# A change to a kernel

A Trainium2 kernel in raw Bass. Each change is traced through the code before it is run; then its result is given, and at the end why.

## The inputs

From the reference program:

~~~python
kernel_name = 'mk_early_fusion_d4_tok_img1024_r4_4bd99d'
~~~

The reference program's inputs, by name, type and shape:

~~~text
x: float32 [32, 3, 96, 96]
txt: float32 [32, 77, 256]
L0_tok_W: float32 [256, 768]
L0_tok_b: float32 [256]
L0_attn_Wq: float32 [256, 256]
L0_attn_bq: float32 [256]
L0_attn_Wk: float32 [256, 256]
L0_attn_bk: float32 [256]
L0_attn_Wv: float32 [256, 256]
L0_attn_bv: float32 [256]
L0_attn_Wo: float32 [256, 256]
L0_attn_bo: float32 [256]
L0_ffn_router_w: float32 [256, 16]
L0_ffn_router_b: float32 [16]
L0_ffn_w_gate: float32 [16, 256, 352]
L0_ffn_w_up: float32 [16, 256, 352]
L0_ffn_w_down: float32 [16, 352, 256]
L0_ffn_sw_gate: float32 [256, 352]
L0_ffn_sw_up: float32 [256, 352]
L0_ffn_sw_down: float32 [352, 256]
L1_attn_f_in_w: float32 [1024, 256]
L1_attn_f_conv_w: float32 [512, 4]
L1_attn_f_conv_b: float32 [512]
L1_attn_f_xproj_w: float32 [48, 512]
L1_attn_f_dt_w: float32 [512, 16]
L1_attn_f_dt_b: float32 [512]
L1_attn_f_A_log: float32 [512, 16]
L1_attn_f_D: float32 [512]
L1_attn_f_out_w: float32 [256, 512]
L1_attn_b_in_w: float32 [1024, 256]
L1_attn_b_conv_w: float32 [512, 4]
L1_attn_b_conv_b: float32 [512]
L1_attn_b_xproj_w: float32 [48, 512]
L1_attn_b_dt_w: float32 [512, 16]
L1_attn_b_dt_b: float32 [512]
L1_attn_b_A_log: float32 [512, 16]
L1_attn_b_D: float32 [512]
L1_attn_b_out_w: float32 [256, 512]
L1_ffn_fast_b: float32 [16, 16]
L1_ffn_w_fc: float32 [1024, 256]
L1_ffn_w_proj: float32 [256, 1024]
L1_ffn_u: float32 [1024, 16]
L1_ffn_v: float32 [16, 256]
L1_ffn_gate: float32 []
L2_attn_W_Q: float32 [256, 256]
L2_attn_W_K: float32 [256, 256]
L2_attn_W_V: float32 [256, 256]
L2_ffn_Wr: float32 [256, 8]
L2_ffn_br: float32 [8]
L2_ffn_W1: float32 [8, 256, 1024]
L2_ffn_b1: float32 [8, 1024]
L2_ffn_W2: float32 [8, 1024, 256]
L2_ffn_b2: float32 [8, 256]
L3_attn_time_decay: float32 [256]
L3_attn_time_first: float32 [256]
L3_attn_w_tk: float32 [256, 256]
L3_attn_w_tv: float32 [256, 256]
L3_attn_w_tr: float32 [256, 256]
L3_attn_w_ck: float32 [256, 1024]
L3_attn_w_cv: float32 [1024, 256]
L3_attn_w_cr: float32 [256, 256]
L3_attn_ln1_g: float32 [256]
L3_attn_ln1_b: float32 [256]
L3_attn_ln2_g: float32 [256]
L3_attn_ln2_b: float32 [256]
L3_attn_mix_k: float32 [1, 1, 256]
L3_attn_mix_v: float32 [1, 1, 256]
L3_attn_mix_r: float32 [1, 1, 256]
L3_attn_cmix_k: float32 [1, 1, 256]
L3_attn_cmix_r: float32 [1, 1, 256]
L3_ffn_w_q: float32 [2048, 256]
L3_ffn_keys: float32 [8, 64, 2, 128]
L3_ffn_expert_down: float32 [4096, 256]
L3_ffn_expert_up: float32 [4096, 256]
L3_ffn_norm_w: float32 [256]
~~~

## The kernel

This version passes the check below. Parts that the changes do not touch are left out, as marked.

~~~python
from collections import namedtuple
from contextlib import ExitStack
import numpy as np
# ... lines 4 to 9 stand in the diff
ALU = mybir.AluOpType
ACT = mybir.ActivationFunctionType
AX = mybir.AxisListType
P = 128
B = 32
GRID = 6
IMG = GRID * GRID
TXT = 77
N = IMG + TXT
# ... lines 19 to 23 left out
GROUPS = B // GB
# ... lines 25 to 33 left out
    def sbuf(self, name, shape, dt=F32):
        return self.stack.enter_context(self.nc.sbuf_tensor(f"{self.name}_{name}", shape, dt))
# ... lines 36 to 60 left out
class Norm:
    def __init__(self, st, mean_ps, var_ps, name="ln", width=GT, square=None, out=None):
# ... lines 63 to 79 left out
    def tensor_var(self, nc, pe, ones, at=1):
# ... lines 81 to 85 left out
    def scalar(self, nc, act, eps_col, at=1):
# ... lines 87 to 89 left out
    def scalar_root(self, nc, act, eps_col, at=1):
# ... lines 91 to 98 left out
    def vector_centre(self, nc, dve, x_all, at=1):
        dve.wait_ge(self.mean_ready, at)
        nc.vector.tensor_tensor(self.centred[:, :, :], x_all,
                                self.mean_ps[:, 0:self.width].unsqueeze(1).to_broadcast([P, DK, self.width]),
                                ALU.subtract).then_inc(self.centred_ready, 1)
    def vector_scale(self, nc, dve, at=1):
        dve.wait_ge(self.rstd_ready, at)
        dve.wait_ge(self.centred_ready, at)
        nc.vector.tensor_tensor(self.out[:, :, :], self.centred[:, :, :],
                                self.rstd[:, :].unsqueeze(1).to_broadcast([P, DK, self.width]),
# ... lines 109 to 123 left out
def tok_and_l0_attn(nc, h, c, h_text, patches, w_t, bias, wq, wk, wv, wo, biases, cos, sin, even):
    H, HD = 16, 16
    UNITS = GB * 4
    PAIRS = UNITS // 2
    ALL_PAIRS = GROUPS * PAIRS
    SWAPPED = [i ^ 1 for i in range(32)]
    LAG = 3
    with Stage(nc, "at0") as st:
# ... lines 132 to 137 left out
        ps = [st.psum(f"ps{i}") for i in range(8)]
# ... lines 139 to 216 left out
        with nc.Block(no_gpsimd_drain=True) as block:
            @block.tensor
            def _(pe):
# ... lines 220 to 237 left out
                def value_rows(f, half):
                    if f >= 2:
                        pe.wait_ge(res_done, 2 * (f - 2) + half + 1)
# ... lines 241 to 249 left out
                def out_proj(back, m):
# ... lines 251 to 255 left out
                    else:
                        pe.wait_ge(res_done, 2 * (back - 1) + m + 1)
# ... lines 258 to 277 left out
                def turn(u):
# ... lines 279 to 284 left out
                    mm.then_inc(t_done, 1)
# ... lines 286 to 337 left out
            def _(act):
# ... lines 339 to 348 left out
                def value_rows(f, half):
# ... lines 350 to 352 left out
                    for odd in range(2):
                        nc.scalar.activation(v[:, f % 2, 2 * half:2 * half + 2, :, odd, odd, :],
                                             ps[(A_BANK, B_BANK)[half]][0:N, :].rearrange("p (b h o e) -> p b h o e", b=2, o=2, e=HD)
                                             [:, :, :, odd, :], ACT.Copy).then_inc(v_done, 1)
                def exps(u):
                    act.wait_ge(mn_done, u + 1)
                    if u >= NE:
                        act.wait_ge(t_done, u - NE + 1)
# ... lines 361 to 363 left out
                def turned_exps(u):
                    act.wait_ge(t_done, u + 1)
                    if u >= NE:
                        act.wait_ge(av_done, 4 * ((u - NE) // 4 + 1))
                    nc.scalar.activation(exT[:, u % NE, :], ps[T_BANK][0:N, 0:4 * N], ACT.Copy).then_inc(exT_done, 1)
# ... lines 369 to 380 left out
                for at in range(ALL_PAIRS + 4):
                    g, p = at // PAIRS, at % PAIRS
                    front = g + 1
                    ahead, turned = front < GROUPS, LAG <= at < ALL_PAIRS + LAG
                    for i in range(2):
                        if turned:
                            turned_exps(2 * (at - LAG) + i)
                        if at < ALL_PAIRS:
# ... lines 389 to 399 left out
            def _(pool):
                def scale(f):
# ... lines 402 to 404 left out
                    nc.gpsimd.tensor_tensor(norm.out[:, :, :], norm.centred[:, :, :],
                                            norm.rstd[:, :].unsqueeze(1).to_broadcast([P, DK, GT]), ALU.mult).then_inc(norm.ready, 1)
# ... lines 407 to 418 left out
                def normalised(u):
                    pool.wait_ge(rs_done, u + 1)
                    e = ex[:, u % NE, :].rearrange("p (j n) -> p j n", n=N)
                    nc.gpsimd.tensor_tensor(e, e, rs[:, u % UNITS, :].unsqueeze(2).to_broadcast([N, 4, N]), ALU.mult)\
# ... lines 423 to 426 left out
                for at in range(ALL_PAIRS):
# ... lines 428 to 437 left out
            def _(dve):
# ... lines 439 to 470 left out
                def least(u):
                    s = ps[S_BANK[u % 4]][0:N, 0:4 * N].rearrange("p (j n) -> p j n", n=N)
                    dve.wait_ge(s_done, 2 * (u // 2 + 1))
                    nc.vector.tensor_reduce(mn[:, u % UNITS, :], s, AX.X, ALU.min).then_inc(mn_done, 1)
# ... lines 475 to 480 left out
                def residual(back, m):
                    cols = group_cols(back)
                    dve.wait_ge(o_done, 2 * back + m + 1)
                    nc.vector.scalar_tensor_tensor(out=h[:, m, cols], in0=ps[(A_BANK, B_BANK)[m]][:, 0:GT],
                                                   scalar=bs[:, 5, m:m + 1], in1=h[:, m, cols],
                                                   op0=ALU.add, op1=ALU.add).then_inc(res_done, 1)
                centre(0)
                for j in range(4):
                    turned_a(0, j)
                    turned_b(0, j)
                for m in range(DK):
                    parities(0, m)
                for at in range(ALL_PAIRS + 8):
# ... lines 494 to 506 stand in the diff
                        total(2 * at)
                    if p == 0 and ahead:
                        centre(front)
                    if 2 <= p <= 5 and ahead:
                        turned_a(front, p - 2)
                    if at < ALL_PAIRS:
                        total(2 * at + 1)
        st.clear()
def l2_attn(nc, h, c, wq, wk, wv):
    MASKED = -1e30
    with Stage(nc, "at2") as st:
        W = {x: st.sbuf(x, [P, DK, D]) for x in ("wq", "wk", "wv")}
        mask = st.sbuf("mask", [N, N])
        ps = [st.psum(f"ps{i}") for i in range(8)]
# ... lines 521 to 531 left out
        (w_in, zero, masked, proj_done, qk_done, v_mm, v_done, s_done, sc_done, mx_done, low_done, ex_done, sm_done, rs_done,
         pr_done, t_done, prT_done, o_done, res_done) = (
            st.sem(x) for x in ("w_in", "zero", "masked", "proj_done", "qk_done", "v_mm", "v_done", "s_done", "sc_done",
                                "mx_done", "low_done", "ex_done", "sm_done", "rs_done", "pr_done", "t_done", "prT_done",
                                "o_done", "res_done"))
# ... lines 537 to 556 left out
        with nc.Block(no_gpsimd_drain=True) as block:
            @block.tensor
            def _(pe):
# ... lines 560 to 568 left out
                def project(g):
                    pe.wait_ge(norm.ready, g + 1)
                    for i, x in enumerate(("wq", "wk")):
                        for m in range(DK):
                            if i == 0 and g >= 2:
                                pe.wait_ge(res_done, DK * (g - 2) + m + 1)
# ... lines 575 to 580 left out
                def turn(g):
# ... lines 582 to 584 left out
                    mm.then_inc(t_done, 1)
# ... lines 586 to 595 left out
                def outputs(g):
                    pe.wait_ge(prT_done, g + 1)
                    pe.wait_ge(v_done, 2 * g + 2)
                    for m in range(DK):
                        if g + 1 < GROUPS:
                            pe.wait_ge(qk_done, 4 * (g + 1) + m + 1)
                        else:
                            pe.wait_ge(res_done, DK * (g - 1) + m + 1)
# ... lines 604 to 625 left out
            def _(act):
                for i in range(GROUPS + 2):
# ... lines 628 to 636 left out
                    if live(i - 1):
                        for j in range(4):
# ... lines 639 to 642 left out
                            nc.scalar.activation(dst[:, j % 2, :], ps[Q_BANK[j]][:, 0:GT], ACT.Copy).then_inc(qk_done, 1)
                    if live(i):
                        norm.scalar_root(nc, act, c["eps"], i + 1)
                    if live(g):
                        act.wait_ge(t_done, g + 1)
                        if g:
                            act.wait_ge(o_done, DK * g)
                        nc.scalar.activation(prT[:, :, :], heads(ps[S_BANK][0:N, 0:GT]), ACT.Copy).then_inc(prT_done, 1)
                    if live(i - 1):
                        for b in range(0, GB, 2):
# ... lines 653 to 655 left out
                            nc.scalar.activation(v[:, (i - 1) % 2, b:b + 2, :],
                                                 ps[V_BANK[b // 2]][0:N, :].rearrange("p (b d) -> p b d", b=2),
                                                 ACT.Copy).then_inc(v_done, 1)
            @block.vector
            def _(dve):
                for i in range(GROUPS + 2):
# ... lines 662 to 666 left out
                    if live(g):
# ... lines 668 to 678 left out
                        nc.vector.tensor_tensor(low[:, :, :], sc[:, :, :], mx[:, :].unsqueeze(2).to_broadcast([N, GB, N]),
                                                ALU.subtract).then_inc(low_done, 1)
# ... lines 681 to 687 left out
                        if g:
                            dve.wait_ge(t_done, g)
# ... lines 690 to 695 left out
                    if live(g):
                        for m in range(DK):
                            dve.wait_ge(o_done, DK * g + m + 1)
                            nc.vector.tensor_tensor(h[:, m, group_cols(g)], ps[Q_BANK[m]][:, 0:GT], h[:, m, group_cols(g)], ALU.add)\
                                .then_inc(res_done, 1)
        st.clear()
def moe(nc, h, c, router_w, router_b, gate_up, down, slots_in, slots_out, share, from_slot):
# ... lines 703 to 715 left out
    with Stage(nc, "moe") as st:
        ps = [st.psum(f"ps{i}") for i in range(8)]
# ... lines 718 to 728 left out
        with Stage(nc, "rt") as sr:
# ... lines 730 to 741 left out
            with Stage(nc, "rn") as sn:
# ... lines 743 to 751 left out
                score_mm, score_done, turned, rows_done = (sn.sem(x) for x in ("score_mm", "score_done", "turned", "rows_done"))
                with nc.Block(no_gpsimd_drain=True) as block:
                    @block.sync
                    def _(sp):
                        sp.dma_start(w_r[:, :, :], router_w.rearrange("(k p) e -> p k e", p=P)).then_inc(loaded, 16)
                        sp.dma_start(b_r[:, :], router_b.to_broadcast([N, E])).then_inc(loaded, 16)
# ... lines 758 to 770 left out
                    def _(pe):
# ... lines 772 to 794 left out
                        def turn(g):
                            for i in range(GB // 2):
                                at = g * GB // 2 + i
                                if at >= 3:
                                    pe.wait_ge(rows_done, at - 2)
# ... lines 800 to 816 left out
                    def _(act):
                        nc.scalar.preload_act_table_set(EXP_LN)
                        def rows(at):
# ... lines 820 to 822 left out
                            nc.scalar.activation(token_rows[0:N, 2 * at:2 * at + 2, :],
                                                 TURN_BANK[at % 3][0:N, :].rearrange("p (b d) -> p b d", b=2), ACT.Copy).then_inc(rows_done, 1)
# ... lines 825 to 838 left out
                    def _(dve):
# ... lines 840 to 849 left out
                        for g in range(GROUPS + LAG):
# ... lines 851 to 854 left out
                            if g >= LAG:
                                dve.wait_ge(score_mm, g - LAG + 1)
                                nc.vector.tensor_tensor(logits[:, (g - LAG) * GB:(g - LAG + 1) * GB, :],
                                                        SCORE_BANK[g % 2][0:N, 0:GB * E].rearrange("p (b e) -> p b e", e=E),
                                                        b_r[:, :].unsqueeze(1).to_broadcast([N, GB, E]), ALU.add).then_inc(score_done, 1)
                sn.clear()
            with Stage(nc, "ch") as sc:
# ... lines 862 to 876 left out
                made, step, counted, spread_ready, gate_mm, up_mm, silu_done, hid_done, shared_mm, hn_done, shared_done = (
                    sc.sem(x) for x in ("made", "step", "counted", "spread_ready", "gate_mm", "up_mm", "silu_done", "hid_done",
# ... lines 879 to 881 left out
                with nc.Block() as block:
# ... lines 883 to 958 left out
                    def _(dve):
# ... lines 960 to 968 left out
                        def gated(u):
# ... lines 970 to 972 left out
                            dve.wait_ge(up_mm, u + 1)
# ... lines 974 to 1047 left out
        with Stage(nc, "xp") as sx:
# ... lines 1049 to 1054 left out
            turned, xT_done, gate_mm, up_mm, silu_done, hid_done, down_mm, out_done = (
                sx.sem(x) for x in ("turned", "xT_done", "gate_mm", "up_mm", "silu_done", "hid_done", "down_mm", "out_done"))
            O_BANK = (7, 5, 7)
            OUTS = len(O_BANK)
            with nc.Block(no_gpsimd_drain=True) as block:
# ... lines 1060 to 1074 left out
                def _(pe):
# ... lines 1076 to 1087 left out
                    for i in range(E):
                        pe.wait_ge(xT_done, 3 * i + 3)
                        for hf, (c0, cn) in enumerate(HALVES):
                            for f, (f0, fn) in enumerate(FB):
# ... lines 1092 to 1105 left out
                                mm.then_inc(up_mm, 1)
# ... lines 1107 to 1119 left out
                def _(act):
                    for i in range(E):
                        act.wait_ge(turned, i + 1)
                        for k in range(DK):
                            nc.scalar.activation(xT[i % 2][:, k, 0:FULL * P], ps[k][:, :], ACT.Copy).then_inc(xT_done, 1)
                        nc.scalar.activation(xT[i % 2][:, :, FULL * P:C], ps[2][:, 0:DK * LAST].rearrange("p (k r) -> p k r", k=DK),
                                             ACT.Copy).then_inc(xT_done, 1)
# ... lines 1127 to 1134 left out
                def _(dve):
                    for i in range(E):
                        for u in range(2 * NF * i, 2 * NF * (i + 1)):
# ... lines 1138 to 1140 left out
                            dve.wait_ge(up_mm, u + 1)
# ... lines 1142 to 1152 left out
def mamba(nc, h, c, params, slots_out, share, from_slot):
    INNER = params[0]["in_t"].shape[1] // 2
    IB = INNER // P
    S = params[0]["a_log"].shape[2]
# ... lines 1157 to 1179 left out
    with Stage(nc, "ssm_late") as sl, Stage(nc, "ssm_rows_in") as sg, Stage(nc, "ssm") as st:
        late = sl.sem("late")
        gathered = [[sg.sem(f"gathered{r}{b}") for b in range(GB)] for r in range(2)]
        part_done, mixed_done, sum_mm, sum_done = (sg.sem(x) for x in ("part_done", "mixed_done", "sum_mm", "sum_done"))
# ... lines 1184 to 1190 left out
        through = [st.sbuf(f"through{d}", [P, IB, P]) for d in range(2)]
        one = st.sbuf("one", [P, 1])
        ps = [st.psum(f"ps{i}") for i in range(8)]
# ... lines 1194 to 1262 left out
        def mix_row(dve, row):
# ... lines 1264 to 1267 left out
            nc.vector.tensor_scalar(part[:, b, :], got[g % 2][b][0][0:N, :], share[:, row, 0:1], None, ALU.mult).then_inc(part_done, 1)
            dve.wait_ge(part_done, row + 1)
# ... lines 1270 to 1279 left out
        def run(parts, lead_in=False):
# ... lines 1281 to 1286 left out
            with nc.Block(no_gpsimd_drain=True) as block:
# ... lines 1288 to 1307 left out
                def _(pe):
# ... lines 1309 to 1320 left out
                    def beside(hf, i):
# ... lines 1322 to 1330 left out
                        if hf.out_cols is not None and i in OUT_MM:
                            m = OUT_MM.index(i)
                            if m:
                                pe.wait_ge(s["res_done"], DK * hf.outs + m)
# ... lines 1335 to 1346 left out
                        if i in X_MM:
# ... lines 1348 to 1350 left out
                            else:
# ... lines 1352 to 1355 left out
                                if hf.out_cols is not None:
                                    pe.wait_ge(s["res_done"], DK * (hf.outs + 1))
# ... lines 1358 to 1377 left out
                        if i in DT_MM:
# ... lines 1379 to 1381 left out
                            else:
                                pe.wait_ge(s["rows_done"], 2 * (hf.fronts + 1))
# ... lines 1384 to 1403 left out
                def _(act):
# ... lines 1405 to 1416 left out
                    def beside(hf, i):
# ... lines 1418 to 1432 left out
                        if hf.front and i in Z_RAW:
# ... lines 1434 to 1437 left out
                            nc.scalar.activation(z[f][:, m, :], XZ[:, 0:GT], ACT.Copy).then_inc(s["z_raw"], 1)
# ... lines 1439 to 1450 left out
                        if hf.front and i == ROWS:
# ... lines 1452 to 1454 left out
                            nc.scalar.activation(bc_rows[:, :], XZ[0:BC, 0:GT], ACT.Copy).then_inc(s["rows_done"], 1)
                            nc.scalar.activation(dt_in[0:R, :], XZ[BC:BC + R, 0:GT], ACT.Copy).then_inc(s["rows_done"], 1)
                            act.wait_ge(s["rows_done"], 2 * hf.fronts + 1)
# ... lines 1458 to 1482 left out
                def _(pool):
                    def input_terms(hf, n, j):
# ... lines 1485 to 1490 left out
                        nc.gpsimd.tensor_tensor(dBu[:, q % 2, j:j + 2, :], du[hf.d][:, j:j + 2, :],
                                                bc[:, q % RING, 0:1, :].to_broadcast([P, 2, GT]), ALU.mult).then_inc(s["dbu_done"], 1)
# ... lines 1493 to 1539 left out
                def _(dve):
# ... lines 1541 to 1571 left out
                    def beside(hf, i):
# ... lines 1573 to 1575 left out
                        if hf.norm_in is not None and i == SCALE:
                            dve.wait_ge(norm.rstd_ready, hf.norms + 1)
                            nc.vector.tensor_tensor(norm.out[:, :, :], norm.centred[:, :, :],
                                                    XZ[:, 0:GT].unsqueeze(1).to_broadcast([P, DK, GT]), ALU.mult).then_inc(norm.ready, 1)
# ... lines 1580 to 1587 left out
                        if hf.out_cols is not None and i in RES:
                            m = RES.index(i)
                            dve.wait_ge(s["o_mm"], DK * hf.outs + m + 1)
                            nc.vector.tensor_tensor(h[:, m, hf.out_cols], XZ[:, 0:GT], h[:, m, hf.out_cols], ALU.add)\
                                .then_inc(s["res_done"], 1)
# ... lines 1593 to 1650 left out
def l1_ffn(nc, h, c, w_fc, w_proj, u_t, v, fast_b, gate):
    HID, RANK = w_fc.shape[0], v.shape[0]
    HB = HID // P
    with Stage(nc, "l1f") as st:
        ps = [st.psum(f"ps{i}") for i in range(8)]
        wfcT = st.sbuf("wfcT", [P, DK, HID])
        wprojT = st.sbuf("wprojT", [P, HB, D])
        with Stage(nc, "l1w") as sw:
# ... lines 1659 to 1670 left out
            with nc.Block() as block:
                @block.sync
                def _(sp):
# ... lines 1674 to 1678 left out
                    sp.dma_start(gt[:, :], gate.to_broadcast([RANK, 1])).then_inc(loaded, 16)
                @block.vector
                def _(dve):
                    dve.wait_ge(loaded, 96)
                    n = 0
                    for w, rows, cols in (("fc", HB, D), ("proj", DK, HID)):
# ... lines 1685 to 1701 left out
                        nc.vector.tensor_tensor(pv, pv, nv, ALU.subtract).then_inc(step, 1)
                        dve.wait_ge(step, n + 7)
                        nc.vector.tensor_tensor(nv, pv, W[:, :, :], ALU.subtract).then_inc(step, 1)
# ... lines 1705 to 1712 left out
                def _(act):
# ... lines 1714 to 1719 left out
                    for i in range(HB + DK * HB // 4):
                        act.wait_ge(turned, i + 1)
                        bank = ps[2 + i % 6]
                        if i < HB:
                            dst = wfcT[:, i // 4, (i % 4) * 256:(i % 4) * 256 + 256]
                            nc.scalar.activation(dst, bank[:, 0:256], ACT.Copy).then_inc(copied, 1)
                        else:
                            m = i - HB
                            nc.scalar.activation(wprojT[:, 2 * m:2 * m + 2, :].rearrange("p a d -> p (a d)"),
                                                 bank[:, :], ACT.Copy).then_inc(copied, 1)
# ... lines 1730 to 1760 left out
        fc_done, relu_done, sq_done, proj_done, res_done = (
            st.sem(x) for x in ("fc_done", "relu_done", "sq_done", "proj_done", "res_done"))
        def live(g):
            return 0 <= g < GROUPS
        with nc.Block(no_gpsimd_drain=True) as block:
            @block.tensor
            def _(pe):
# ... lines 1768 to 1777 left out
                def down(g, j):
                    if g:
                        pe.wait_ge(res_done, DK * (g - 1) + j + 1)
# ... lines 1781 to 1821 left out
            def _(dve):
                for i in range(GROUPS + 1):
# ... lines 1824 to 1837 left out
                    if live(i - 1):
                        cols = group_cols(i - 1)
                        for j in range(DK):
                            dve.wait_ge(proj_done, DK * (i - 1) + j + 1)
                            nc.vector.tensor_tensor(h[:, j, cols], h[:, j, cols], ps[6 + j][:, 0:GT], ALU.add).then_inc(res_done, 1)
        st.clear()
def l2_ffn(nc, h, c, wr, br, w1, b1, w2, b2, row_expert):
    E = wr.shape[1]
    HID = w1.shape[3]
    HB = HID // P
# ... lines 1848 to 1850 left out
    with Stage(nc, "ex2") as st:
        ps = [st.psum(f"ps{i}") for i in range(8)]
# ... lines 1853 to 1876 left out
        with nc.Block() as block:
            @block.sync
            def _(sp):
                sp.dma_start(w_r[:, :, :], wr.rearrange("(k p) e -> p k e", p=P)).then_inc(s["loaded"], 16)
                sp.dma_start(b_r[:, :], br.to_broadcast([GB, E])).then_inc(s["loaded"], 16)
                for r in range(B):
                    i = r % WB
                    sp.wait_ge(s["id_in"], 16 * (r // GB + 1))
                    if r >= WB:
                        sp.wait_ge(s["down_done"], r - WB + 1)
                        sp.wait_ge(s["res_done"], DK * (r - WB + 1))
# ... lines 1888 to 1902 left out
            def _(pe):
# ... lines 1904 to 1938 left out
                def down(r):
                    i = r % WB
                    if r >= 2:
                        pe.wait_ge(s["res_done"], DK * (r - 1))
# ... lines 1943 to 1993 left out
            def _(dve):
# ... lines 1995 to 2031 left out
                for r in range(B):
# ... lines 2033 to 2040 left out
                    for j in range(DK):
                        at = h[:, j, r * N:(r + 1) * N]
                        nc.vector.scalar_tensor_tensor(out=at, in0=DOWN_BANK[r % 2][:, j * N:(j + 1) * N], scalar=B2[r % WB][:, j:j + 1],
                                                       in1=at, op0=ALU.add, op1=ALU.add).then_inc(s["res_done"], 1)
                    if g < GROUPS and i == 3:
                        choose(g)
        st.clear(pool_dmas=True)
FAR = -1e38
def rwkv(nc, h, c, wk, wv, wr, ck, cv, cr, cols):
    HID = ck.shape[1]
    HB = HID // P
    NC = 11
    DECAY, FIRST, G1, B1, G2, B2, MK, MV, MR, CK, CR = range(NC)
    MIXES = (MK, MV, MR, CK, CR)
    with Stage(nc, "rw_late") as sl, Stage(nc, "rw") as st:
# ... lines 2056 to 2060 left out
        rest = st.sbuf("rest", [P, NC, DK])
        first_neg = st.sbuf("first_neg", [P, DK])
        ps = [st.psum(f"ps{i}") for i in range(8)]
# ... lines 2064 to 2092 left out
        with nc.Block() as block:
# ... lines 2094 to 2109 left out
            def _(dve):
                dve.wait_ge(s["loaded"], 64)
                nc.vector.tensor_scalar(rest[:, :, :], col[:, :, :], -1.0, 1.0, ALU.mult, ALU.add).then_inc(s["rested"], 1)
# ... lines 2113 to 2128 left out
        with nc.Block(no_gpsimd_drain=True) as block:
# ... lines 2130 to 2216 left out
            def _(act):
# ... lines 2218 to 2233 left out
                def shifted(g, i):
                    act.wait_ge(s["h1_done"], DK * (g + 1))
                    for k in range(DK):
                        nc.scalar.activation(rows(back[:, i, k, :])[:, :, 1:N], rows(h1[:, k, :])[:, :, 0:N - 1],
                                             ACT.Copy, scale=rest[:, MIXES[i], k:k + 1]).then_inc(s["back_done"], 1)
                def shifted_channel(g, i):
                    act.wait_ge(s["h2_done"], DK * (g + 1))
                    for k in range(DK):
                        nc.scalar.activation(rows(back[:, i, k, :])[:, :, 1:N], rows(h2[:, k, :])[:, :, 0:N - 1],
                                             ACT.Copy, scale=rest[:, MIXES[i], k:k + 1]).then_inc(s["back2_done"], 1)
# ... lines 2244 to 2263 left out
                def channel_gate(g):
                    if g:
                        act.wait_ge(s["res_done"], DK * g)
# ... lines 2267 to 2270 left out
                for i in range(GROUPS + 2):
# ... lines 2272 to 2321 left out
                    if live(early):
                        for k in range(DK):
# ... lines 2324 to 2326 left out
                            nc.scalar.activation(v[:, early % 2, k, :], ps[T_BANK[k]][:, 0:GT], ACT.Copy).then_inc(s["v_done"], 1)
# ... lines 2328 to 2334 left out
            def _(dve):
# ... lines 2336 to 2372 left out
                def output(g, k):
# ... lines 2374 to 2378 left out
                    nc.vector.tensor_tensor(h[:, k, group_cols(g)], h[:, k, group_cols(g)], cg[:, k, :], ALU.add)\
                        .then_inc(s["res_done"], 1)
# ... lines 2381 to 2406 left out
                def lags(g, k):
# ... lines 2408 to 2414 left out
                    nc.vector.tensor_tensor(rows(s_[:, k, :]), PPp[:, k, :, 0:N], kp[:, g % 2, k, :, 1:N + 1], ALU.subtract)\
# ... lines 2416 to 2433 left out
                def differences(g, k):
                    dve.wait_ge(s["aap_done"], DK * g + k + 1)
                    nc.vector.tensor_tensor(rows(d1[:, k, :]), AAp[:, k, :, 0:N], rows(v[:, g % 2, k, :]), ALU.subtract)\
# ... lines 2437 to 2508 left out
def peer(nc, h, c, wq, keys_t, down_t, up, norm_w, out):
    HEADS, KEYS, TOP = keys_t.shape[1] // 2, keys_t.shape[2], 8
    CH = HEADS * TOP
    EB = KEYS // 2
    PB = 2
    PT = PB * N
    CHUNK = 512 // (PB * EB)
    CHUNKS = [(t, min(CHUNK, N - t)) for t in range(0, N, CHUNK)]
    SETS = 2 * HEADS
    STEPS = B // PB
    with Stage(nc, "peer_out") as so, Stage(nc, "peer") as st:
        out_sent = so.sem("out_sent")
        big_in = so.sem("big_in")
        ps = [st.psum(f"ps{i}") for i in range(8)]
        kq = st.sbuf("kq", [P, DK, SETS * KEYS])
        down = st.sbuf("down", [P, DK, EB, P])
        w_up = st.sbuf("up", [P, EB, D])
        nw = st.sbuf("nw", [P, DK])
        ramp = st.sbuf("ramp", [P, P])
        eps6 = st.sbuf("eps6", [P, 1])
        norm = Norm(st, ps[0], ps[0], "ln", PT)
        log2, rms = norm.log_var, norm.rstd
# ... lines 2531 to 2537 stand in the diff
        def second_moment(pe, k):
            pe.wait_ge(s["sq2"], k + 1)
            for m in range(DK):
                mm = nc.tensor.matmul(ps[0][:, 0:PT], c["ones"][:, :], norm.square[:, m, :], start=(m == 0), stop=(m == DK - 1))
            mm.then_inc(s["ms_mm"], 1)
        def root_mean_square(act, k):
            act.wait_ge(norm.ready, k + 1)
# ... lines 2545 to 2556 left out
        hid = st.sbuf("hid", [P, EB, PT])
# ... lines 2558 to 2560 left out
        weight = st.sbuf("weight", [P, EB, PB, N])
        top = st.sbuf("top", [N, PB, SETS, TOP])
        idx = st.sbuf("idx", [N, PB, SETS, TOP], U32)
        pair = st.sbuf("pair", [N, PB, HEADS, TOP, TOP])
        best = st.sbuf("best", [N, PB, HEADS, TOP])
        at = st.sbuf("at", [N, PB, HEADS, TOP], U32)
        at_hi = st.sbuf("at_hi", [N, PB * HEADS, TOP], U32)
        at_lo = st.sbuf("at_lo", [N, PB * HEADS, TOP], U32)
        hit1 = st.sbuf("hit1", [N, PB * HEADS, TOP, TOP])
        hit2 = st.sbuf("hit2", [N, PB * HEADS, TOP, TOP])
        i1 = st.sbuf("i1", [N, PB * HEADS, TOP])
        i2 = st.sbuf("i2", [N, PB * HEADS, TOP])
# ... lines 2573 to 2582 stand in the diff
        def best_experts(dve, k):
            first = 1 if k else 4
            for b in range(PB):
                for i in range(SETS):
                    if i % HEADS == 0:
                        dve.wait_ge(s["sim_mm"], k * (2 * PB) + 2 * b + i // HEADS + 1)
                    nc.vector.max(top[:, b, i, :], ps[first + 2 * b + i // HEADS][0:N, (i % HEADS) * KEYS:(i % HEADS + 1) * KEYS])\
                        .then_inc(s["top_done"], 1)
                for i in range(SETS):
                    dve.wait_ge(s["top_done"], k * (PB * SETS) + SETS * b + i + 1)
# ... lines 2593 to 2596 left out
                nc.vector.tensor_tensor(pair[:, b, :, :, :], sets[:, :, 0, :].unsqueeze(3).to_broadcast([N, HEADS, TOP, TOP]),
                                        sets[:, :, 1, :].unsqueeze(2).to_broadcast([N, HEADS, TOP, TOP]), ALU.add)\
                    .then_inc(s["pair_done"], 1)
                dve.wait_ge(s["pair_done"], k * PB + b + 1)
                for i in range(HEADS):
                    nc.vector.max(best[:, b, i, :], pair[:, b, i, :, :].rearrange("p a k -> p (a k)")).then_inc(s["best_done"], 1)
                for i in range(HEADS):
                    dve.wait_ge(s["best_done"], k * (PB * HEADS) + HEADS * b + i + 1)
                    nc.vector.max_index(at[:, b, i, :], best[:, b, i, :], pair[:, b, i, :, :].rearrange("p a k -> p (a k)"))\
                        .then_inc(s["at_done"], 1)
            dve.wait_ge(s["at_done"], k * (PB * HEADS) + PB * HEADS)
            dve.wait_ge(s["idx_done"], k * (PB * SETS) + PB * SETS)
# ... lines 2609 to 2612 left out
            shape = [N, PB * HEADS, TOP, TOP]
            ids = idx[:, :, :, :].rearrange("p b (h s) k -> p (b h) s k", s=2)
            steps = ramp[0:N, 0:TOP].unsqueeze(1).unsqueeze(1).to_broadcast(shape)
            for i, (hit, place) in enumerate(((hit1, at_hi), (hit2, at_lo))):
                nc.vector.tensor_tensor(hit[:, :, :, :], steps, place[:, :, :].unsqueeze(3).to_broadcast(shape), ALU.is_equal)\
                    .then_inc(s["hit_done"], 1)
            for i, hit in enumerate((hit1, hit2)):
                dve.wait_ge(s["hit_done"], k * 2 + i + 1)
                nc.vector.tensor_tensor(hit[:, :, :, :], hit[:, :, :, :], ids[:, :, i, :].unsqueeze(2).to_broadcast(shape),
# ... lines 2622 to 2634 left out
            for b in range(PB):
                nc.vector.tensor_scalar(codes[:, 1, b * CH:(b + 1) * CH], half_[:, b * CH:(b + 1) * CH], float(b * EB), None, ALU.add)\
# ... lines 2637 to 2641 left out
        def similarities(pe, k):
# ... lines 2643 to 2646 left out
            for b in range(PB):
# ... lines 2648 to 2652 left out
        def codes_turned(pe, k):
            pe.wait_ge(s["code_done"], (k + 1) * (2 + PB))
            for i in range(3):
                mm = nc.tensor.transpose(ps[7][:, i * N:(i + 1) * N], codes[:, i, :], c["ident"][0:N, 0:N])
            mm.then_inc(s["t_done"], 1)
        def steps(backs, fronts, afters):
            with nc.Block(no_gpsimd_drain=True) as block:
                @block.sync
                def _(sp):
# ... lines 2662 to 2666 left out
                    for k, back in enumerate(backs):
                        sp.wait_ge(s["res_done"], (k + 1) * DK)
                        sp.dma_start(out[:, :, back], h[:, :, back]).then_inc(out_sent, 16)
                @block.tensor
                def _(pe):
                    def hidden(k, i):
                        if i >= 3:
                            pe.wait_ge(s["gelu_done"], k * HU + i - 2)
                        elif k:
                            pe.wait_ge(s["idx_done"], (k + 1) * PB * SETS)
                        for jj in range(J):
                            for m in range(DK):
                                mm = nc.tensor.matmul(ps[1 + i % 3][:, jj * PT:(jj + 1) * PT], down[:, m, i * J + jj, :],
                                                      xn[:, m, :], start=(m == 0), stop=(m == DK - 1))
                        mm.then_inc(s["hid_mm"], 1)
# ... lines 2682 to 2687 stand in the diff
                        elif k == 0 or ch == 0:
                            pe.wait_ge(s["idx_done"], (k + 1) * PB * SETS)
# ... lines 2690 to 2697 stand in the diff
                            for j in range(SETS // 2):
                                i = half * SETS // 2 + j
                                mm = nc.tensor.matmul(ps[1 + 2 * m + half][:, j * KEYS:(j + 1) * KEYS],
                                                      w_q[:, i, m * P:(m + 1) * P], keys[:, i, :], start=True, stop=True)
                            mm.then_inc(kq_mm, 1)
                    norm.tensor_mean(nc, pe, c["ones"], lambda m: h[:, m, pair_cols(0)])
                    norm.tensor_var(nc, pe, c["ones"], 1)
# ... lines 2705 to 2719 left out
                    for k in range(len(backs)):
                        for i in range(HU if k else 0):
# ... lines 2722 to 2724 left out
                            if 0 <= i - LAG < NC:
                                weights(k, i - LAG)
                        for ch in range(HU - LAG if k else 0, NC):
                            weights(k, ch)
# ... lines 2729 to 2731 left out
                        pe.wait_ge(s["gelu_done"], (k + 1) * HU)
                        pe.wait_ge(s["evac_done"], (k + 1) * NC)
# ... lines 2734 to 2737 left out
                        for m in range(DK):
                            for j in range(EB):
                                if m == 0 and j % J == 0:
                                    pe.wait_ge(s["wgt_done"], k * HU + j // J + 1)
                                mm = nc.tensor.matmul(ps[5 + m][:, 0:PT], w_up[:, j, m * P:(m + 1) * P], hid[:, j, :],
                                                      start=(j == 0), stop=(j == EB - 1))
                            mm.then_inc(s["up_mm"], 1)
                            if afters[k] is not None and m == 0:
                                second_moment(pe, k + 2)
                @block.scalar
                def _(act):
# ... lines 2749 to 2758 stand in the diff
                        nc.scalar.activation(weight[:, :, :, t0:t0 + n],
                                             ps[4 + ch % HB][:, 0:n * PB * EB].rearrange("p (t b j) -> p j b t", b=PB, j=EB),
                                             ACT.Copy).then_inc(s["evac_done"], 1)
                    def gelu(k, i):
                        act.wait_ge(s["hid_mm"], k * HU + i + 1)
                        nc.scalar.activation(hid[:, i * J:(i + 1) * J, :].rearrange("p j n -> p (j n)"),
                                             ps[1 + i % 3][:, 0:J * PT], ACT.Gelu).then_inc(s["gelu_done"], 1)
# ... lines 2766 to 2776 left out
                    for k in range(len(backs)):
                        for i in range(HU if k else 0):
# ... lines 2779 to 2781 left out
                            if 0 <= i - LAG < NC:
                                evacuate(k, i - LAG)
                        for ch in range(HU - LAG if k else 0, NC):
                            evacuate(k, ch)
                        if afters[k] is not None:
                            nc.scalar.preload_act_table_set(EXP_LN)
                            norm.scalar(nc, act, c["eps"], k + 3)
                            root_mean_square(act, k + 2)
                @block.gpsimd
                def _(pool):
                    nc.gpsimd.iota(ramp[:, :], pattern=[[1, P]], base=0, channel_multiplier=0,
# ... lines 2793 to 2803 stand in the diff
                    def one_hot(k, ch):
# ... lines 2805 to 2819 stand in the diff
                    scaled_input(dve, 1)
                    norm.vector_centre(nc, dve, h[:, :, pair_cols(1)], 2)
                    for m in range(DK):
                        for half in range(2):
                            dve.wait_ge(kq_mm, 2 * m + half + 1)
                            nc.vector.tensor_copy(kq[:, m, half * 512:(half + 1) * 512], ps[1 + 2 * m + half][:, :])\
                                .then_inc(kq_done, 1)
# ... lines 2827 to 2830 left out
                    for k, back in enumerate(backs):
                        for ch in range(NC):
                            one_hot(k, ch)
                        if fronts[k] is not None:
                            dve.wait_ge(s["hid_mm"], (k + 1) * HU)
# ... lines 2836 to 2838 left out
                        dve.wait_ge(s["gelu_done"], (k + 1) * HU)
                        dve.wait_ge(s["evac_done"], (k + 1) * NC)
                        for i in range(HU):
                            block_ = hid[:, i * J:(i + 1) * J, :]
                            nc.vector.tensor_tensor(block_, block_, weight[:, i * J:(i + 1) * J, :, :].rearrange("p j b n -> p j (b n)"),
                                                    ALU.mult).then_inc(s["wgt_done"], 1)
# ... lines 2845 to 2848 left out
                        for m in range(DK):
                            dve.wait_ge(s["up_mm"], k * DK + m + 1)
                            nc.vector.tensor_tensor(h[:, m, back], h[:, m, back], ps[5 + m][:, 0:PT], ALU.add).then_inc(s["res_done"], 1)
            st.clear()
        after = lambda g: pair_cols(g) if g < STEPS else None
# ... lines 2854 to 2946 left out
def kernel(**inputs):
# ... lines 2948 to 2951 left out
    for stage, parts in layout({k: np.asarray(v) for k, v in inputs.items()}).items():
        aps[stage] = {}
        for name, value in parts.items():
            value = np.ascontiguousarray(value)
# ... lines 2956 to 2962 left out
~~~

## The check

Each version is built for the chip and then run in the instruction-level simulator with its race detector on. The run must end, and the outputs must be finite and agree with the reference within bounds. A version can fail by a data race, a semaphore race, a deadlock, NaN or inf, wrong values, a read of memory that it has not written, or a refusal by the build. The simulator fills memory that was never written with NaN and refuses most reads of bytes that still belong to an earlier tile.

## Change 1, to the kernel above

~~~diff
--- before.py
+++ after.py
@@ -4,6 +4,7 @@
 import concourse.bass as bass
 from concourse import mybir
 F32 = mybir.dt.float32
+BF16 = mybir.dt.bfloat16
 BF16 = mybir.dt.bfloat16
 U32 = mybir.dt.uint32
 I32 = mybir.dt.int32
@@ -494,13 +495,13 @@
                     g, p = at // PAIRS, at % PAIRS
                     front, back = g + 1, g - 1
                     ahead = front < GROUPS
-                    if at < ALL_PAIRS:
-                        least(2 * at)
-                        least(2 * at + 1)
                     if 3 <= p <= 6 and ahead:
                         turned_b(front, p - 3)
                     if p in (6, 7) and back >= 0:
                         residual(back, p - 6)
+                    if at < ALL_PAIRS:
+                        least(2 * at)
+                        least(2 * at + 1)
                     if p in (6, 7) and ahead:
                         parities(front, p - 6)
                     if at < ALL_PAIRS:
@@ -2531,7 +2532,7 @@
         xn = st.sbuf("xn", [P, DK, PT])
         names = ("sq2", "ms_mm", "log2_done", "rms_done", "xn_done", "sim_mm", "top_done", "idx_done", "pair_done", "best_done", "at_done",
                  "split_done", "hit_done", "mul_done", "sel_done", "u_done", "bits_done", "code_done", "t_done", "ct_done",
-                 "hid_mm", "gelu_done", "rows_done", "hot_done", "cols_done", "g_mm", "evac_done", "wgt_done", "up_mm", "res_done")
+                 "hid_mm", "gelu_done", "rows_done", "hot_done", "lead_done", "rest_done", "part_done", "cols_done", "g_mm", "evac_done", "wgt_done", "up_mm", "res_done")
         s = {x: st.sem(x) for x in names}
         def pair_cols(g):
             return bass.ds(g * PT, PT)
@@ -2573,10 +2574,14 @@
         i2u, odd = (st.sbuf(x, [N, PB * CH], U32) for x in ("i2u", "odd"))
         half_ = st.sbuf("half", [N, PB * CH], U32)
         codes = st.sbuf("codes", [N, 3, PB * CH])
-        codesT = st.sbuf("codesT", [P, 3, N])
+        value = st.sbuf("value", [P, N])
+        rest = st.sbuf("rest", [P, N])
+        parts = st.sbuf("parts", [P, 3, N], BF16)
+        codesT, LEAD = ps[7][:, 0:2 * N].rearrange("p (a n) -> p a n", n=N), ps[7][:, 3 * N:4 * N]
         HB = 3
-        hot_rows = st.sbuf("hot_rows", [P, HB, CHUNK, P])
-        hot_cols = st.sbuf("hot_cols", [P, HB, CHUNK, PB * EB])
+        hot_rows = st.sbuf("hot_rows", [P, HB, CHUNK, P], BF16)
+        hot_cols = st.sbuf("hot_cols", [P, HB, CHUNK, PB * EB], BF16)
+        hot_parts = st.sbuf("hot_parts", [P, HB, 3, CHUNK, PB * EB], BF16)
         J = 2
         HU = EB // J
         NC = len(CHUNKS)
@@ -2682,6 +2687,7 @@
                     def weights(k, ch):
                         at = k * NC + ch
                         pe.wait_ge(s["rows_done"], at + 1)
+                        pe.wait_ge(s["lead_done"], at + 1)
                         pe.wait_ge(s["cols_done"], at + 1)
                         if ch >= HB:
                             pe.wait_ge(s["evac_done"], at - HB + 1)
@@ -2690,8 +2696,9 @@
                         else:
                             pe.wait_ge(s["res_done"], (k - 1) * DK + ch)
                         for t in range(CHUNKS[ch][1]):
-                            mm = nc.tensor.matmul(ps[4 + ch % HB][:, t * PB * EB:(t + 1) * PB * EB], hot_rows[:, at % HB, t, :],
-                                                  hot_cols[:, at % HB, t, :], start=True, stop=True)
+                            for i in range(3):
+                                mm = nc.tensor.matmul(ps[4 + ch % HB][:, t * PB * EB:(t + 1) * PB * EB], hot_rows[:, at % HB, t, :],
+                                                      hot_parts[:, at % HB, i, t, :], start=(i == 0), stop=(i == 2))
                         mm.then_inc(s["g_mm"], 1)
                     def keyed(m):
                         for half in range(2):
@@ -2749,10 +2756,12 @@
                     def turned_codes(k):
                         act.wait_ge(s["t_done"], k + 1)
                         if k:
-                            act.wait_ge(s["rows_done"], k * NC)
+                            act.wait_ge(s["lead_done"], k * NC)
                             act.wait_ge(s["cols_done"], k * NC)
-                        nc.scalar.activation(codesT[:, :, :].rearrange("p a n -> p (a n)"), ps[7][:, 0:3 * N], ACT.Copy)\
-                            .then_inc(s["ct_done"], 1)
+                        nc.scalar.activation(parts[:, 0, :], ps[7][:, 2 * N:3 * N], ACT.Copy).then_inc(s["ct_done"], 1)
+                        nc.scalar.activation(value[:, :], ps[7][:, 2 * N:3 * N], ACT.Copy).then_inc(s["ct_done"], 1)
+                        act.wait_ge(s["ct_done"], 3 * k + 1)
+                        nc.scalar.activation(LEAD, parts[:, 0, :], ACT.Copy).then_inc(s["ct_done"], 1)
                     def evacuate(k, ch):
                         t0, n = CHUNKS[ch]
                         act.wait_ge(s["g_mm"], k * NC + ch + 1)
@@ -2793,11 +2802,23 @@
                                    allow_small_or_imprecise_dtypes=True).then_inc(set_, 1)
                     nc.gpsimd.memset(eps6[:, :], 1e-6).then_inc(set_, 1)
                     for k in range(len(backs)):
+                        pool.wait_ge(s["ct_done"], 3 * k + 2)
+                        if k:
+                            pool.wait_ge(s["cols_done"], k * NC)
+                        nc.gpsimd.tensor_tensor(rest[:, :], value[:, :], parts[:, 0, :], ALU.subtract).then_inc(s["rest_done"], 1)
+                        pool.wait_ge(s["rest_done"], k + 1)
+                        nc.gpsimd.tensor_copy(parts[:, 1, :], rest[:, :]).then_inc(s["part_done"], 1)
+                        pool.wait_ge(s["part_done"], 2 * k + 1)
+                        nc.gpsimd.tensor_tensor(parts[:, 2, :], rest[:, :], parts[:, 1, :], ALU.subtract).then_inc(s["part_done"], 1)
+                        pool.wait_ge(s["part_done"], 2 * k + 2)
                         for ch, (t0, n) in enumerate(CHUNKS):
                             at = k * NC + ch
                             pool.wait_ge(s["hot_done"], at + 1)
-                            nc.gpsimd.tensor_tensor(hot_cols[:, at % HB, 0:n, :], hot_cols[:, at % HB, 0:n, :],
-                                                    codesT[:, 2, t0:t0 + n].unsqueeze(2).to_broadcast([P, n, PB * EB]), ALU.mult)\
+                            if at >= HB:
+                                pool.wait_ge(s["g_mm"], at - HB + 1)
+                            nc.gpsimd.tensor_tensor(hot_parts[:, at % HB, 1:3, 0:n, :],
+                                                    hot_cols[:, at % HB, 0:n, :].unsqueeze(1).to_broadcast([P, 2, n, PB * EB]),
+                                                    parts[:, 1:3, t0:t0 + n].unsqueeze(3).to_broadcast([P, 2, n, PB * EB]), ALU.mult)\
                                 .then_inc(s["cols_done"], 1)
                 @block.vector
                 def _(dve):
@@ -2805,15 +2826,22 @@
                         t0, n = CHUNKS[ch]
                         at = k * NC + ch
                         if ch == 0:
-                            dve.wait_ge(s["ct_done"], k + 1)
+                            dve.wait_ge(s["t_done"], k + 1)
                         if at >= HB:
                             dve.wait_ge(s["g_mm"], at - HB + 1)
+                            dve.wait_ge(s["cols_done"], at - HB + 1)
                         nc.vector.tensor_tensor(hot_rows[:, at % HB, 0:n, :], ramp[:, :].unsqueeze(1).to_broadcast([P, n, P]),
                                                 codesT[:, 0, t0:t0 + n].unsqueeze(2).to_broadcast([P, n, P]), ALU.is_equal)\
                             .then_inc(s["rows_done"], 1)
                         nc.vector.tensor_tensor(hot_cols[:, at % HB, 0:n, :], ramp[:, 0:PB * EB].unsqueeze(1).to_broadcast([P, n, PB * EB]),
                                                 codesT[:, 1, t0:t0 + n].unsqueeze(2).to_broadcast([P, n, PB * EB]), ALU.is_equal)\
                             .then_inc(s["hot_done"], 1)
+                        if ch == 0:
+                            dve.wait_ge(s["ct_done"], 3 * k + 3)
+                        dve.wait_ge(s["hot_done"], at + 1)
+                        nc.vector.tensor_tensor(hot_parts[:, at % HB, 0, 0:n, :], hot_cols[:, at % HB, 0:n, :],
+                                                LEAD[:, t0:t0 + n].unsqueeze(2).to_broadcast([P, n, PB * EB]), ALU.mult)\
+                            .then_inc(s["lead_done"], 1)
                     norm.vector_centre(nc, dve, h[:, :, pair_cols(0)], 1)
                     norm.vector_scale(nc, dve, 1)
                     dve.wait_ge(loaded, 48)
~~~

### Trace

1. Hunks in order.
- A second `BF16 = mybir.dt.bfloat16` binding.
- In `tok_and_l0_attn`'s vector loop, `least(2*at)` and `least(2*at+1)` move below `turned_b` and `residual`.
- In `peer`, three new semaphores: `lead_done`, `rest_done`, `part_done`.
- SBUF `codesT` becomes a view of PSUM `ps[7]` columns 0:2N. `LEAD` is `ps[7]` columns 3N:4N. New `value`, `rest`, `parts`, `hot_parts`; `hot_rows` and `hot_cols` become bf16.
- `weights` waits on `lead_done` and runs three matmuls per t.
- `turned_codes` becomes three ScalarE copies, with `ct_done` rising by 3 per k.
- GpSimd splits the value into parts and makes `hot_parts[1:3]`.
- VectorE `one_hot` starts on `t_done`, reads `codesT` and `LEAD` from bank 7, and makes `hot_parts[0]`.

2. The first hunk rebinds the same value, so it has no effect.

3. Does the `least` move close a cycle? At p = 6 VectorE now waits in `residual(back, 0)` for `o_done >= 2*back + 1` before `least(2*at)` runs. A cycle would need out_proj(back, 0) on TensorE to sit behind something that needs `mn_done` of this trip. The attention of the last pair of group back has its turned copy at p = 2 (`LAG = 3`), well before p = 6. The issue order of `out_proj` against the scores is left out, so no printed line shows a cycle. All semaphore counts stay as they were, because the calls are only reordered.

4. Space. With N = 113, `SETS*KEYS = 1024` and two halves of 512, PB*EB = 64 and CHUNK = 8 follow. Per partition, `hot_rows` goes 12288 to 6144 bytes, `hot_cols` 6144 to 3072, and `hot_parts` adds 3*3*8*64*2 = 9216. `codesT` drops 1356, and `value`, `rest`, `parts` add 452 + 452 + 678. The net is +226 bytes, which is small. In bank 7, 4N = 452 fp32 columns fit in 512.

5. Operand legality. VectorE's `tensor_tensor` takes one PSUM input (`codesT` or `LEAD`) and one SBUF input, which respects the one-PSUM-input limit. ScalarE writes `LEAD` as fp32, a 4-byte dtype. GpSimd's new and changed instructions touch only `value`, `parts`, `rest`, `hot_cols` and `hot_parts`, all in SBUF. Its widest pattern has three free dims [2, n, 64], as `hit` has in the printed code on VectorE. Both matmul operands are bf16.

6. Values. `parts[0]` is the bf16 lead, `rest = value - parts[0]`, `parts[1]` is its bf16 rounding, and `parts[2]` the remainder. The three parts carry the fp32 value closely. One-hot entries 0 and 1 are exact in bf16, and a product with 0 or 1 is exact. The group `start=(i == 0), stop=(i == 2)` sums in fp32. Groups for successive t use disjoint columns and do not interleave, so a later `start` clearing the bank's bits does not hurt finished data.

7. First-write check. `value` and `parts[0]` come from ScalarE before `ct_done` 3k+2, which GpSimd awaits. `parts[1]` and `parts[2]` are each followed by a `part_done` wait on GpSimd itself (2k+1, 2k+2) before being read. `LEAD` is written before `ct_done` 3k+3, which VectorE awaits before reading it. `hot_parts` is complete for n columns when `lead_done` and `cols_done` reach at+1, and PE reads only `range(CHUNKS[ch][1])`. The last chunk has n = 1.

8. Slot reuse. At at = 3, slot 0: VectorE waits `g_mm >= 1` and `cols_done >= 1` before overwriting `hot_rows` and `hot_cols`. PE's `g_mm` 1 follows its wait on `lead_done` 1, so VectorE's own earlier reads of slot 0 are finished too. GpSimd waits `g_mm >= 1` before writing `hot_parts`. A middle trip, at = 15 (k = 1, ch = 0), needs `g_mm` and `cols_done` 13. Each count has one incrementing engine. For k = 1 ScalarE waits `lead_done` and `cols_done` 15 before rewriting `parts[0]`, `value` and `LEAD`. GpSimd waits `cols_done` 15 before rewriting `rest` and the parts.

9. Does anything overwrite `codesT` in bank 7 too early? The printed weights use banks 4..6 and hidden uses 1..3. Up uses 5 and 6, the moments use 0, and similarities for k > 0 are read from 1..4. `codes_turned(k+1)` waits `code_done`, which VectorE makes in a later best_experts; the weights' waits on rows, lead and cols cover all reads of the earlier step. The bytes are safe.

10. Deadlock at the start of a step? GpSimd needs `ct_done` 3k+2, ScalarE needs `t_done`, and VectorE's first two one-hot operations need only `t_done`. VectorE then needs the third copy, which needs only ScalarE's first. No printed cycle.

11. Can two engines be in bank 7 at once? After `t_done` reaches k+1, two waits pass together. ScalarE has `act.wait_ge(s["t_done"], k + 1)` and then reads `ps[7][:, 2*N:3*N]` twice and writes `LEAD` at 3N:4N. VectorE has `dve.wait_ge(s["t_done"], k + 1)` and then reads `codesT[:, 0, t0:t0+n]` and `codesT[:, 1, ...]`, which are columns 0:2N of the same bank on all 128 partitions. Columns are disjoint, but the Trainium skill's PSUM page says two engines in one bank and quadrant collide even at disjoint columns, ScalarE against VectorE and reads against reads included.

12. Is there an ordering line? For k = 0, `at >= HB` is false, so chunk 0 has no further wait before the two reads. VectorE's `ct_done` 3k+3 wait comes only after both have been issued. ScalarE's third copy waits only for `ct_done` 3k+1, its own; its `lead_done` wait for k > 0 concerns the previous step. So ScalarE's reads and its write of `LEAD` are unordered with VectorE's `hot_rows` and `hot_cols` reads of chunk 0. Before the change VectorE waited for the single copy and read SBUF. Later chunks follow 3k+3 and meet no ScalarE access to bank 7 in that step.

13. Weighing. Bytes, slots, counts, legality and arithmetic all close on printed lines. The remaining fault is the unordered sharing of bank 7 by ScalarE and VectorE at chunk 0 of every step, a write against reads among it. Both sides start from the same semaphore value, so overlap is likely rather than rare. The forecast is a PSUM bank conflict reported as a race. The doubt is whether the check catches disjoint columns of one bank.

Verdict before the run: it fails with a data race (chance of passing: 42 in 100).

### Result

The version failed with a data race.

~~~text
PsumBankConflict: PSUM bank conflict (core 0): Activation READ(peer_ps7) and the earlier DVE READ(peer_ps7) both use PSUM bank 7, partitions 0-31, and nothing orders them: the earlier instruction is DVE instruction #3756 and engine Activation is only synchronized with DVE instructions through #3754.
Prior Instruction I-46132 : DVE TensorTensor out=[dt.bfloat16@peer_hot_cols_set:[[1536, 128], [1, 512]]] in=[dt.float32@peer_ramp_set:[[128, 128], [0, 8], [1, 64]], dt.float32@peer_ps7_set+113:[[512, 128], [1, 8], [0, 64]]] op=AluOpType.is_equal  update:S[peer_hot_done]++1
Current Instruction I-43822 : ACT Activation wait:S[peer_t_done]>=1 out=[dt.bfloat16@peer_parts_set:[[339, 128], [1, 113]]] in=[dt.float32@peer_ps7_set+226:[[512, 128], [1, 113]], 0, 1, 0] func=ActivationFunctionType.Copy  update:S[peer_ct_done]++1
~~~

## Trying a fix

Steps 11 and 12 found this: Activation I-43822, waiting only `peer_t_done>=1`, and DVE I-46132, reading `ps7` from column 113, are unordered in bank 7. VectorE's chunk 0 must follow all three ScalarE copies, so `ct_done` 3k+3 has to precede its first read.

~~~diff
--- before.py
+++ after.py
@@ -2827,5 +2827,5 @@
                         at = k * NC + ch
                         if ch == 0:
-                            dve.wait_ge(s["t_done"], k + 1)
+                            dve.wait_ge(s["ct_done"], 3 * k + 3)
                         if at >= HB:
                             dve.wait_ge(s["g_mm"], at - HB + 1)
@@ -2837,6 +2837,4 @@
                                                 codesT[:, 1, t0:t0 + n].unsqueeze(2).to_broadcast([P, n, PB * EB]), ALU.is_equal)\
                             .then_inc(s["hot_done"], 1)
-                        if ch == 0:
-                            dve.wait_ge(s["ct_done"], 3 * k + 3)
                         dve.wait_ge(s["hot_done"], at + 1)
                         nc.vector.tensor_tensor(hot_parts[:, at % HB, 0, 0:n, :], hot_cols[:, at % HB, 0:n, :],
~~~

With `ct_done` 3k+3 first, every read of bank 7 in VectorE's `one_hot` follows ScalarE's copies of its step, and ScalarE's next copies follow `lead_done` k*NC. The three copies need no one-hot result of their own step, so no cycle shows. PE's transpose reaches VectorE through ScalarE. No bytes or increments change. The remaining risk is a second fault in later steps or in left-out lines that the first stop hid; it weighs little. Chance of passing: 86 in 100.

The patched version passed the check.

The run confirms that the earlier `ct_done` wait removes the reported conflict, and nothing that it had hidden shows; the patched version was not run on a chip. The patch cures the fault. It gives up the overlap of VectorE's two chunk-0 compares with ScalarE's copies, and keeps the rest of the change. No other printed place needs mending. The moved `least` calls ran only together with the rest.

## Why change 1 failed

The deciding rule is on the Trainium skill's PSUM page: two different engines may not access one bank and 32-partition quadrant at once. Before the change, `codesT` lay in SBUF and `dve.wait_ge(s["ct_done"], k + 1)` preceded the compares.

The page reports wrong data and `PSUM_COLLISION` where such reads overlap, which the shared trigger makes likely. This kernel on a chip: not run.

The trace in hindsight. The forecast was right. Steps 11 and 12 decided it, and they hold.

Step 10 is false for k >= 1 in "VectorE's first two one-hot operations need only `t_done`": there `at >= HB` holds, so chunk 0 also waits for `g_mm` and `cols_done` at `at - HB + 1`, as step 8 says. These counts, and the `lead_done` and `cols_done` k*NC for which ScalarE's first copy waits, belong to the previous step, so its finding survives.

The space sum recounts to +226 bytes. Step 3 leaned on the left-out order of `out_proj`; the patched version keeps the moved `least` calls and passes, which settles that in the simulator. Step 13's doubt is settled: the check does catch disjoint columns of one bank.

To carry over. When an operand moves from SBUF into a PSUM bank that another engine still reads or writes, check that a wait orders every pair of accesses by the two engines to that bank and quadrant, disjoint columns and read against read included. An engine released by the same semaphore value as the other is not ordered with it.
